# A change to a kernel

A Trainium2 kernel in raw Bass. Each change is traced through the code before it is run; then its result is given, and at the end why.

## The inputs

From the reference program:

~~~python
kernel_name = 'mk_cond_seq_d4_seqx_r8_7ae296'
~~~

The reference program's inputs, by name, type and shape:

~~~text
x: float32 [32, 128, 144]
cond_1152: float32 [32, 144]
L0_cond_g1: float32 [1]
L0_cond_g2: float32 [1]
L0_cond_qkv_w: float32 [432, 144]
L0_cond_qkv_b: float32 [432]
L0_cond_qg: float32 [1]
L0_cond_kg: float32 [1]
L0_cond_proj_w: float32 [144, 144]
L0_cond_proj_b: float32 [144]
L0_cond_fc1_w: float32 [576, 144]
L0_cond_fc1_b: float32 [576]
L0_cond_fc2_w: float32 [144, 576]
L0_cond_fc2_b: float32 [144]
L0_cond_ada_w: float32 [864, 144]
L0_cond_ada_b: float32 [864]
L1_cond_w_qkv: float32 [144, 432]
L1_cond_b_qkv: float32 [432]
L1_cond_w_proj: float32 [144, 144]
L1_cond_b_proj: float32 [144]
L1_cond_w_fc1: float32 [144, 576]
L1_cond_b_fc1: float32 [576]
L1_cond_w_fc2: float32 [576, 144]
L1_cond_b_fc2: float32 [144]
L1_cond_w_ada: float32 [144, 864]
L1_cond_b_ada: float32 [864]
L2_cond_qkv_w: float32 [144, 432]
L2_cond_qkv_b: float32 [432]
L2_cond_out_w: float32 [144, 144]
L2_cond_out_b: float32 [144]
L2_cond_w1: float32 [144, 576]
L2_cond_b1: float32 [576]
L2_cond_w2: float32 [576, 144]
L2_cond_b2: float32 [144]
L2_cond_ada_w: float32 [144, 864]
L2_cond_ada_b: float32 [864]
L3_cond_qkv_w: float32 [144, 432]
L3_cond_qkv_b: float32 [432]
L3_cond_proj_w: float32 [144, 144]
L3_cond_proj_b: float32 [144]
L3_cond_fc1_w: float32 [144, 576]
L3_cond_fc1_b: float32 [576]
L3_cond_fc2_w: float32 [576, 144]
L3_cond_fc2_b: float32 [144]
L3_cond_ada_w: float32 [144, 864]
L3_cond_ada_b: float32 [864]
~~~

## The kernel

This version passes the check below. Parts that the changes do not touch are left out, as marked.

~~~python
from contextlib import ExitStack
import concourse.bass as bass
from concourse import mybir
F32 = mybir.dt.float32
BF16 = mybir.dt.bfloat16
ALU = mybir.AluOpType
ACT = mybir.ActivationFunctionType
AX_X = mybir.AxisListType.X
LAYERS = 4
FLOW = "aaat"
KINDS = "a" * LAYERS
SEQS, TOK, DIM = 32, 128, 144
HEADS = 16
HD = DIM // HEADS
HIDDEN = 4 * DIM
REM = DIM - 128
COPIES = 7
REM_ROWS = COPIES * REM
MID_ROW, LOW_ROW, BIAS_ROW = 64, 96, 48
GB = 4
GT = GB * TOK
H1_BUFS = 3
GROUPS = SEQS // GB
NG = LAYERS * GROUPS
QKM = 96
QKT = 2 * DIM // QKM
FCT = 5
FCM = [128, 128, 128, 128, 64]
Q_PARTS = (0, 0, 0, 1, 1, 2)
K_PARTS = (1, 0, 2, 0, 1, 0)
PARTS = len(Q_PARTS) * HD
HALF = 64
MASK_ROW = PARTS
MAX_ROW = HALF - 2
MASKED = -1e20
BLOCKS, SAME = 16, TOK // 16
STACK_LOADS = 4
PIECES = 8
LAST_STORE = 4 * 3 - 1
O_ROW = 96
CH = 4
CHUNKS = HEADS // CH
STEPS = GB * CHUNKS
CHUNK_ORDER = (0, 2, 1, 3)
PBUFS = 4
def layer_of(g):
    return g // GROUPS
def flow_of(g):
    return FLOW[layer_of(g)]
def place_of(i):
    b, k = divmod(i, CHUNKS)
    return b, CHUNK_ORDER[k]
def first_seq(g):
    return (g % GROUPS) * GB
def ok(g):
    return 0 <= g < NG
def flow_is(g, flow):
    return ok(g) and flow_of(g) == flow
def normed_heads(g):
    return ok(g) and layer_of(g) == 0
USES = {
# ... lines 62 to 72 left out
}
for _i in range(STEPS):
    USES[f"S{_i}"] = ("score", _i % 2, "max_done", _i)
for _T in range(QKT):
    USES[f"Q{_T}"] = ("score", 0, "qk_taken", _T)
    USES[f"X{_T}"] = ("score", (0, 1, 1)[_T], "qk_scaled", _T)
BANK = {name: use[:2] for name, use in USES.items()}
def uses_of(g):
    J, L, M, P, Q = g + 1, g + 2, g + 3, g - 1, g - 2
    scores = {pair: [(f"S{2 * pair}", of), (f"S{2 * pair + 1}", of)] for pair, of in
              ((0, J), (1, J), (2, J), (3, J), (4, J), (5, g), (6, g), (7, g))}
    t, late = flow_is(J, "t"), normed_heads(L)
    order = [("T2_0", Q), ("OD2", P), ("Q1", L), ("T2_1", Q)]
    order += scores[5] + ([("V1", g)] if flow_is(g, "a") else []) + ([("V0", J)] if t else [])
    order += [("Q2", L), ("OD3", P), ("mT2", g)] + ([("V1", J)] if t else [])
    order += [("F0", Q), ("F1", Q)] + scores[6] + [("F2", Q), ("F3", Q)] + scores[7] + [("F4", Q)]
# ... lines 89 to 94 left out
BODIES = range(-3, NG + 3)
USE_BEFORE = {}
# ... lines 97 to 101 left out
W_COLS = 3 * DIM + HIDDEN
ONES = 8
CONSTS = 4 + 1 + QKM // HEADS + 2 + 1 + 1
MASKS = 6 + 2 + 3
PER_GROUP = {
    "exp_table": 1, "gelu_table": 1,
    "n1_stats": GB, "n1_aggr": GB, "n1_var": 3, "n1_rstd": 1, "n1_ready": GB + 1,
    "n2_stats": GB, "n2_aggr": GB, "n2_var": 3, "n2_rstd": 1, "n2_ready": GB + 1,
    "h1_parts": 4, "h2_parts": 4,
    "t1_done": 2, "t2_done": 2,
    "h1_ready": 8, "h2_ready": 8,
    "qk_done": QKT, "qk_taken": QKT, "qk_high": QKT, "qk_mid": QKT, "qk_low": QKT,
    "v_done": 2, "v_ready": 2,
    "score_done": STEPS, "max_done": STEPS, "max_high": GB, "max_low": GB,
    "mT_done": GB, "mT_copied": GB,
    "st_done": STEPS, "exp_done": STEPS, "pv_done": STEPS,
    "o_copied": GB, "o_tok_done": GB, "o_recip": GB, "o_normed": GB, "o_flip_done": GB, "oT_ready": GB,
    "proj_done": 2, "proj_gated": 2, "x_attn": 2,
    "fc1_done": FCT, "gelu_ready": FCT, "fc2_done": 2, "mlp_gated": 2, "x_mlp": 2,
    "mods1": 2, "mods2": 2,
    "v_mixed": 4, "ordered_q": PIECES // 2, "ordered_q_late": PIECES // 2, "ordered_k": PIECES,
    "qk_rest": QKT, "qk_sq": QKT, "norm_done": 1, "norm_max": 1, "norm_ln": 1, "norm_exp": 1, "norm_y2": 1, "norm_t": 1,
    "norm_y": 1, "spread_done": QKT, "qk_scaled": QKT,
}
PER_GROUP_DMA = {"parts_stored": 4 * 3, "stack_loaded": STACK_LOADS, "m_loaded0": 2, "m_loaded1": 2, "m_loaded2": 2,
                 "m_loaded3": 2, "gates0_loaded": 1, "gates1_loaded": 1,
                 "v_stored": GB, "v_loaded": 1}
TOKEN_ONLY = {"v_mixed", "ordered_q", "ordered_q_late", "ordered_k", "v_stored", "v_loaded"}
FIRST_TOKEN_GROUP = FLOW.index("t") * GROUPS
GELU = [ACT.Gelu_apprx_tanh, ACT.Gelu_apprx_tanh, ACT.Gelu_apprx_tanh, ACT.Gelu]
def blocks_kernel(nc, t, out):
    ctx = ExitStack()
    with ctx:
        def sb(name, shape, dt=F32):
            return ctx.enter_context(nc.sbuf_tensor(name, shape, dt))
        def ps(name):
            return ctx.enter_context(nc.psum_tensor(name, [128, 512], F32))
        x = sb("x", [128, SEQS, DIM])
        w_h = [sb(f"w_h{l}", [128, W_COLS]) for l in range(LAYERS)]
        w_h_rem = [sb(f"w_h_rem{l}", [128, W_COLS], BF16) for l in range(LAYERS)]
        w_o = [sb(f"w_o{l}", [128, DIM]) for l in range(LAYERS)]
        w_o_rem = [sb(f"w_o_rem{l}", [128, DIM]) for l in range(LAYERS)]
        w_f2 = [sb(f"w_f2{l}", [128, FCT, DIM]) for l in range(LAYERS)]
        mod_main = sb("mod_main", [128, LAYERS, 4, SEQS])
        mod_rem = sb("mod_rem", [REM_ROWS, LAYERS, 4, SEQS])
# ... lines 147 to 169 left out
        HALF_STACK = HEADS * GT // 2 // 2
# ... lines 171 to 234 left out
        stack_dram = [nc.dram_tensor(f"stack_dram{i}", [2, HALF, HEADS, GT], BF16, kind="Internal").ap() for i in range(2)]
        gates_dram = nc.dram_tensor("gates_dram", [LAYERS, 2, SEQS, DIM], F32, kind="Internal").ap()
        v_dram = nc.dram_tensor("v_dram", [2, HEADS, GT // 2, HD], F32, kind="Internal").ap()
        S = {name: ctx.enter_context(nc.semaphore(name)) for name in [*PER_GROUP, *PER_GROUP_DMA]}
        setup = {name: ctx.enter_context(nc.semaphore("set_" + name)) for name in (
# ... lines 240 to 242 left out
        def need(eng, name, g, k):
            unit, n = (1, PER_GROUP[name]) if name in PER_GROUP else (16, PER_GROUP_DMA[name])
            if name in TOKEN_ONLY:
                g = g - FIRST_TOKEN_GROUP
            value = unit * (n * g + k + 1)
            if value > 0 and g < NG:
                eng.wait_ge(S[name], value)
        def bank_of(use):
            at, i = BANK[use]
            return banks[at][i]
        def rows_of(g, b):
            return x[:, first_seq(g) + b, :]
        def pair_of(g, h):
            at = first_seq(g) + 2 * h
            return x[:, at:at + 2, :].rearrange("p b n -> p (b n)")
        def columns_of(tile, flow, b):
            if flow == "a":
                return tile[:, b * TOK:(b + 1) * TOK].rearrange("p (t f e) -> p t f e", f=2, e=BLOCKS // 2)
            return tile[:, :].rearrange("p (f t b e) -> p b t f e", f=2, t=SAME, b=GB)[:, b]
        def by_halves(tile):
            return tile.rearrange("p (t f e) -> p t f e", f=2, e=BLOCKS // 2)
        def score_columns(s, g, c, b, j, rows):
            at = c // 2 * HALF
            room = stack[g % 2][s][at:at + rows, :]
            e = (CH * c + j) % (HEADS // 2)
            if flow_of(g) == "a":
                return room.rearrange("p (h n) -> p h n", h=HEADS // 2)[:, e, b * TOK:(b + 1) * TOK]
            return room.rearrange("p (e n) -> p e n", n=TOK)[:, b * (BLOCKS // 2) + e, :]
        def piece_of(g, s, k):
            n = 2 * BLOCKS // PIECES
            return (stack[g % 2][s].rearrange("p (c m) -> p c m", m=TOK)[:, k * n:(k + 1) * n, :],
                    stage[s].rearrange("p (m c) -> p c m", m=TOK)[:, k * n:(k + 1) * n, :])
        @block.sync
        def _(eng):
# ... lines 277 to 295 left out
            def load_gates(g, w):
                if not ok(g):
                    return
                need(eng, ("proj_gated", "mlp_gated")[w], g - 1, 1)
                at = first_seq(g)
                src = gates_dram[layer_of(g), w, at:at + GB].rearrange("b n -> (b n)")
                eng.dma_start(gates[:, w, :, :].rearrange("p b n -> p (b n)"), src.partition_broadcast(128))\
                   .then_inc(S[f"gates{w}_loaded"], 16)
            def store_parts(L):
                if not ok(L):
                    return
                for i, (part, ready) in enumerate(((part_high, "qk_high"), (part_mid, "qk_mid"),
                                                   (part_low, "qk_low"))):
                    need(eng, ready, L, QKT - 1)
                    if i == 0:
                        need(eng, "stack_loaded", L - 2, STACK_LOADS - 1)
                    for s, T, p0, p1 in ((0, 0, 0, QKM), (0, 1, 0, DIM - QKM), (1, 1, DIM - QKM, QKM), (1, 2, 0, QKM)):
                        copies = (Q_PARTS, K_PARTS)[s]
# ... lines 314 to 324 left out
                            eng.dma_start(dst, src).then_inc(S["parts_stored"], 16)
            def load_stack(L):
                if not ok(L):
                    return
                need(eng, "parts_stored", L, LAST_STORE)
                if flow_of(L) == "a":
                    if L == 1:
                        eng.wait_ge(setup["split"], 7 * LAYERS)
                    need(eng, "st_done", L - 2, STEPS - 1)
                    for s in range(2):
                        for f in range(2):
                            eng.dma_start(stack[L % 2][s][f * HALF:(f + 1) * HALF, :],
                                          stack_dram[L % 2][s, :, f * HEADS // 2:(f + 1) * HEADS // 2, :]
                                          .rearrange("r h n -> r (h n)")).then_inc(S["stack_loaded"], 16)
                    return
                need(eng, "ordered_q", L - 1, PIECES // 2 - 1)
                need(eng, "ordered_q_late", L - 1, PIECES // 2 - 1)
                need(eng, "ordered_k", L - 1, PIECES - 1)
                for s in range(2):
                    for f in range(2):
                        eng.dma_start(stage[s][f * HALF:(f + 1) * HALF, :].rearrange("r (h n) -> r h n", h=HEADS),
                                      stack_dram[L % 2][s, :, :, f * GT // 2:(f + 1) * GT // 2])\
                           .then_inc(S["stack_loaded"], 16)
            def mask_on(L):
                need(eng, "stack_loaded", L - 2, STACK_LOADS - 1)
                eng.dma_start(stack_dram[L % 2][0, MASK_ROW:MASK_ROW + SAME], mask_q[:, :]
                              .rearrange("p (o n) -> p o n", o=1).broadcast_to([SAME, HEADS, GT]))\
                   .then_inc(setup["mask_on"], 16)
                eng.wait_ge(setup["mask_on"], 16 * (L - FIRST_TOKEN_GROUP + 1))
            def store_values(J):
                if not flow_is(J, "t"):
                    return
                for i in range(GB):
                    need(eng, "v_ready", J, i // 2)
                    if i == 0:
                        need(eng, "v_loaded", J - 1, 0)
                    n = i % 2 * TOK
                    eng.dma_start(v_dram[i // 2, :, n:n + TOK, :].rearrange("h t d -> t h d"),
                                  v_tok[:, i, :].rearrange("p (h d) -> p h d", d=HD)).then_inc(S["v_stored"], 16)
            def load_values(J):
                if not flow_is(J, "t"):
                    return
                need(eng, "v_stored", J, GB - 1)
                need(eng, "v_mixed", J - 1, 3)
                eng.dma_start(v_mix[:, :, :].rearrange("p (f b) n -> p f (b n)", f=2),
                              v_dram.rearrange("f h t d -> f (h t d)").rearrange("f (r c) -> r f c", r=128))\
                   .then_inc(S["v_loaded"], 16)
            def load_max(g, b):
                if not flow_is(g, "a"):
                    return
                need(eng, "mT_copied", g, b)
                if b == 0:
                    need(eng, "stack_loaded", g, STACK_LOADS - 1)
                for f in range(2):
                    at = f * HALF
                    row = f * HALF + MAX_ROW
                    eng.dma_start(stack[g % 2][0][row:row + 2, :].rearrange("r (h n) -> r h n", n=GT)
                                  [:, :, b * TOK:(b + 1) * TOK], max_T[at:at + HEADS, b, :]).then_inc(S[f"m_loaded{b}"], 16)
            def store_out(g):
                if not ok(g) or layer_of(g) < LAYERS - 1:
                    return
                need(eng, "x_mlp", g, 1)
                at = first_seq(g)
                eng.dma_start(out[at:at + GB].rearrange("b t d -> t b d"), x[:, at:at + GB, :])\
                   .then_inc(setup["out"], 16)
            eng.wait_ge(setup["pads"], 64)
            eng.wait_ge(setup["mods_done"], LAYERS)
            def body(g):
                J, L = g + 1, g + 2
                if L in (FIRST_TOKEN_GROUP, FIRST_TOKEN_GROUP + 1):
                    mask_on(L)
                load_max(g, 2)
                store_values(J)
                if not normed_heads(L):
                    store_parts(L)
                load_max(g, 3)
                store_out(g - 3)
                load_gates(g, 0)
                load_values(J)
                load_max(J, 0)
                load_gates(g - 1, 1)
                if normed_heads(L) and not normed_heads(g + 3):
                    store_parts(L)
                load_max(J, 1)
                if normed_heads(L) and normed_heads(g + 3):
                    store_parts(L)
                load_stack(L)
# ... lines 412 to 415 left out
        def _(eng):
# ... lines 417 to 458 left out
            def mods_of(g, i):
                if not ok(g):
                    return
                need(eng, ("h1_ready", "h2_ready")[i], g - 1, 7)
                at = first_seq(g)
                name = ("mods1", "mods2")[i]
                eng.tensor_copy(mods[i][:, :, :], mod_main[:, layer_of(g), 2 * i:2 * i + 2, at:at + GB])\
                   .then_inc(S[name], 1)
                eng.tensor_copy(mods_rem[i][:, :, :], mod_rem[:, layer_of(g), 2 * i:2 * i + 2, at:at + GB])\
                   .then_inc(S[name], 1)
            def rstd_of(g, i):
                if not ok(g):
                    return
                need(eng, ("n1_var", "n2_var")[i], g, 2)
                need(eng, ("n1_ready", "n2_ready")[i], g - 1, GB - 1)
                eng.tensor_tensor(rstd[i][:, :], var[i][:, :], neg_half[:, :], ALU.pow)\
                   .then_inc(S[("n1_rstd", "n2_rstd")[i]], 1)
            def add_mlp(g, h):
                if not ok(g):
                    return
                need(eng, "mlp_gated", g, h)
                eng.tensor_tensor(pair_of(g, h), pair_of(g, h), gated[1][:, h, :], ALU.add).then_inc(S["x_mlp"], 1)
            def low(L, T):
                if not ok(L):
                    return
                need(eng, "qk_mid", L, T)
                if T == 0:
                    need(eng, "parts_stored", L - 1, LAST_STORE)
                eng.tensor_tensor(part_low[:, T, :], qk_rest[:, T, :], part_mid[:, T, :], ALU.subtract)\
                   .then_inc(S["qk_low"], 1)
            def order_keys(g, b):
                if not flow_is(g, "t"):
                    return
                need(eng, "stack_loaded", g, STACK_LOADS - 1)
                if b == 0:
                    need(eng, "st_done", g - 2, STEPS - 1)
                for k in (2 * b, 2 * b + 1):
                    eng.tensor_copy(*piece_of(g, 1, k)).then_inc(S["ordered_k"], 1)
            eng.wait_ge(setup["mods_kept"], 2 * LAYERS + 1)
            def body(g):
                J, L, M, P, Q = g + 1, g + 2, g + 3, g - 1, g - 2
                if not normed_heads(L):
                    low(L, 1)
                    low(L, 2)
                mods_of(P, 1)
                mods_of(M, 0)
                order_keys(J, 0)
                rstd_of(M, 0)
                order_keys(J, 1)
                add_mlp(Q, 0)
                rstd_of(P, 1)
                order_keys(J, 2)
                order_keys(J, 3)
                add_mlp(Q, 1)
                if normed_heads(L):
                    for T in range(QKT):
                        low(L, T)
                if not normed_heads(M):
                    low(M, 0)
            for g in BODIES:
                body(g)
        @block.scalar
        def _(eng):
            eng.wait_ge(setup["c"], 32)
            eng.activation(c_exp[:, 0, :], cT[:, :], ACT.Exp, scale=-1.0).then_inc(setup["c_exp"], 1)
            eng.activation(c_exp_rem[:, 0, :], cT_rem[0:REM, :], ACT.Exp, scale=-1.0)\
               .then_inc(setup["c_exp"], 1)
            for h in range(4):
                n = SEQS // 4
                eng.dma_start(x[:, h * n:(h + 1) * n, :], t["x"][h * n:(h + 1) * n].rearrange("b t d -> t b d"))\
# ... lines 529 to 544 left out
            for l in range(LAYERS):
                eng.wait_ge(setup["mods_done"], l + 1)
                eng.activation(gate_rows[:, l, :], mod_banks[l][1][0:SEQS, 0:2 * DIM], ACT.Copy if l else ACT.Tanh)\
                   .then_inc(setup["gates_kept"], 1)
            def first_use(name, g, func):
                need(eng, name, g - 1, 0)
                k = ("exp_table", "gelu_table").index(name)
                eng.activation(table_use[:, 1 + k:2 + k], table_use[:, 0:1], func).then_inc(S[name], 1)
            def modulated(g, i, h):
# ... lines 554 to 570 left out
                for b in (2 * h, 2 * h + 1):
                    c = (b % 2) * 256
                    eng.activation(columns_of((h1T[g % H1_BUFS], h2T)[i], flow, b), by_halves(bank[:, c:c + TOK]), ACT.Identity,
                                   bias=mods[i][:, 0, b:b + 1], scale=mods[i][:, 1, b:b + 1])\
                       .then_inc(S[("h1_ready", "h2_ready")[i]], 1)
            def exponentials(g, pair):
                if not ok(g):
                    return
                for i in (2 * pair, 2 * pair + 1):
                    need(eng, "st_done", g, i)
                    if i >= PBUFS:
                        need(eng, "pv_done", g, i - PBUFS)
                    else:
                        need(eng, "pv_done", g - 1, i - PBUFS + STEPS)
                    eng.activation(probs[:, i % PBUFS, :], st_bank[i % 2][:, :], ACT.Exp, scale=float(HD) ** -0.5)\
                       .then_inc(S["exp_done"], 1)
            def square(L, T):
                need(eng, "qk_taken", L, T)
                if T == 0:
                    need(eng, "qk_low", L - 1, QKT - 1)
                eng.activation(qk_sq[:, T, :], qk_raw[:, T, :], ACT.Square).then_inc(S["qk_sq"], 1)
            def norm_log(L):
                need(eng, "norm_max", L, 0)
                eng.activation(norm_t[:, 0, :], norm2, ACT.Ln).then_inc(S["norm_ln"], 1)
            def norm_root(L):
                need(eng, "norm_ln", L, 0)
                eng.activation(norm_y[:, 0, :], norm_t[:, 0, :], ACT.Exp, scale=-0.5)\
                   .then_inc(S["norm_exp"], 1)
            def high(L, T):
                if not ok(L):
                    return
                if T == 0:
                    need(eng, "parts_stored", L - 1, LAST_STORE)
                if normed_heads(L):
                    need(eng, "qk_scaled", L, T)
                    src = qk_raw[:, T, :]
                else:
                    need(eng, "qk_done", L, T)
                    src = bank_of(f"Q{T}")[0:QKM, :]
                eng.activation(part_high[:, T, :], src, ACT.Copy).then_inc(S["qk_high"], 1)
            def values(J, h):
                need(eng, "v_done", J, h)
                bank = bank_of(f"V{h}")[:, 0:2 * DIM]
                if flow_of(J) == "t":
                    need(eng, "v_stored", J - 1, GB - 1)
                    eng.activation(v_tok[:, 2 * h:2 * h + 2, :].rearrange("p b n -> p (b n)"), bank, ACT.Copy)\
                       .then_inc(S["v_ready"], 1)
                    return
                need(eng, "pv_done", J - 1, 8 * h + 7)
                eng.activation(v_aug[:, 2 * h:2 * h + 2, :, 0:HD],
                               bank.rearrange("p (b h d) -> p b h d", b=2, d=HD), ACT.Copy)\
                   .then_inc(S["v_ready"], 1)
            def mixed_values(J, h):
                if not flow_is(J, "t"):
                    return
                need(eng, "v_loaded", J, 0)
                need(eng, "pv_done", J - 1, 8 * h + 7)
                n = BLOCKS // 2
                for f in range(2):
                    src = v_mix[:, 2 * f:2 * f + 2, :].rearrange("p i n -> p (i n)").rearrange("p (b e d) -> p b e d", b=GB, d=HD)
                    eng.activation(v_aug[:, 2 * h:2 * h + 2, f * n:(f + 1) * n, 0:HD], src[:, 2 * h:2 * h + 2], ACT.Copy)\
                       .then_inc(S["v_mixed"], 1)
            def order_queries(g, b):
                if not flow_is(g, "t"):
                    return
                need(eng, "stack_loaded", g, STACK_LOADS - 1)
                if b == 2:
                    need(eng, "st_done", g - 2, STEPS - 1)
                for k in (2 * b, 2 * b + 1):
                    out_piece, in_piece = piece_of(g, 0, k)
                    eng.activation(out_piece, in_piece, ACT.Copy).then_inc(S["ordered_q_late"], 1)
            def copy_max(g, b):
                if not ok(g):
                    return
                need(eng, "mT_done", g, b)
                if g and flow_of(g - 1) == "a":
                    need(eng, f"m_loaded{b}", g - 1, 1)
                else:
                    need(eng, "st_done", g - 1, (b + 1) * CHUNKS - 1)
                n = HALF + HEADS
                eng.activation(max_T[0:n, b, :], bank_of(f"mT{b}").bitcast(BF16)[0:n, 0:TOK], ACT.Copy)\
                   .then_inc(S["mT_copied"], 1)
            def copy_o(g, b):
                if not ok(g):
                    return
                need(eng, "pv_done", g, (b + 1) * CHUNKS - 1)
                if b >= 2:
                    need(eng, "o_tok_done", g, b - 2)
                else:
                    need(eng, "o_tok_done", g - 1, b + 2)
                eng.activation(o_feat[:, b % 2, :], o_bank[b % 2][:, :], ACT.Copy).then_inc(S["o_copied"], 1)
            def copy_oT(g, b):
                if not ok(g):
                    return
                need(eng, "o_flip_done", g, b)
                need(eng, "proj_done", g - 1, b // 2)
                bank = bank_of(f"OD{b}")
                eng.activation(oT_rem[O_ROW:O_ROW + REM, b * TOK:(b + 1) * TOK],
                               bank[O_ROW:O_ROW + REM, TOK:2 * TOK], ACT.Copy)
                eng.activation(oT[:, b * TOK:(b + 1) * TOK], bank[:, 0:TOK], ACT.Copy).then_inc(S["oT_ready"], 1)
            def gelus(g, tiles):
                if not ok(g):
                    return
                need(eng, "fc2_done", g - 1, 1)
                for T in tiles:
                    need(eng, "fc1_done", g, T)
                    m = FCM[T]
                    eng.activation(gelu[0:m, T, :], bank_of(f"F{T}")[0:m, :], GELU[layer_of(g)])\
                       .then_inc(S["gelu_ready"], 1)
# ... lines 680 to 683 left out
            def body(g):
                J, L, M, P, Q = g + 1, g + 2, g + 3, g - 1, g - 2
# ... lines 686 to 695 left out
                modulated(Q, 1, 1)
                if flow_is(g, "a"):
                    values(g, 1)
                if flow_is(J, "t"):
                    values(J, 0)
                copy_oT(P, 3)
# ... lines 702 to 704 left out
                exponentials(g, 2)
                if flow_is(J, "t"):
                    values(J, 1)
                if ok(Q):
                    first_use("gelu_table", Q, GELU[layer_of(Q)])
                gelus(Q, (0, 1))
                copy_o(g, 0)
                gelus(Q, (2,))
                if late:
                    for T in range(QKT):
                        square(L, T)
                gelus(Q, (3, 4))
                if late:
                    norm_log(L)
                if ok(Q):
                    first_use("exp_table", Q, ACT.Exp)
                exponentials(g, 3)
                if late:
                    norm_root(L)
                copy_max(g, 3)
                exponentials(g, 4)
                copy_oT(g, 0)
                copy_o(g, 1)
                modulated(M, 0, 0)
                exponentials(g, 5)
                modulated(M, 0, 1)
                if flow_is(J, "a"):
                    values(J, 0)
                order_queries(J, 2)
                copy_max(J, 0)
                exponentials(g, 6)
                if late:
                    high(L, 0)
                    high(L, 1)
                copy_oT(g, 1)
                copy_o(g, 2)
                order_queries(J, 3)
                exponentials(g, 7)
                if late:
                    high(L, 2)
                if not normed_heads(M):
                    high(M, 0)
                copy_max(J, 1)
            for g in BODIES:
                body(g)
        @block.vector
        def _(eng):
            eng.memset(stage_room[:, :], 0.0).then_inc(setup["stage_clear"], 1)
            for l in range(LAYERS):
                eng.memset(w_o_rem[l][:, :], 0.0).then_inc(setup["stage_clear"], 1)
            eng.memset(oT_rem[0:O_ROW, :], 0.0).then_inc(setup["ones"], 1)
            for buf in (*h1T_rem, h2T_rem, oT_rem[O_ROW:128]):
                eng.memset(buf[:, :], 1.0).then_inc(setup["ones"], 1)
            eng.memset(gelu[64:128, FCT - 1, :], 1.0).then_inc(setup["ones"], 1)
            eng.memset(table_use[:, :], 0.0).then_inc(setup["ones"], 1)
            eng.memset(v_aug[:, :, :, :], 1.0).then_inc(setup["ones"], 1)
            eng.wait_ge(setup["c_exp"], 2)
            eng.tensor_scalar(c_exp[:, 1, :], c_exp[:, 0, :], 1.0, None, ALU.add).then_inc(setup["silu"], 1)
            eng.tensor_scalar(c_exp_rem[:, 1, :], c_exp_rem[:, 0, :], 1.0, None, ALU.add).then_inc(setup["silu"], 1)
            eng.memset(silu_rem[:, :], 1.0).then_inc(setup["silu"], 1)
            eng.wait_ge(setup["silu"], 3)
# ... lines 766 to 780 left out
            def statistics(g, i):
                if not ok(g):
                    return
                pre = ("n1", "n2")[i]
                if i == 0:
                    need(eng, "x_mlp", g - GROUPS, 1)
                else:
                    need(eng, "x_attn", g, 1)
                need(eng, pre + "_ready", g - 1, GB - 1)
                for b in range(GB):
                    eng.bn_stats(stats[i][:, b, :], rows_of(g, b)).then_inc(S[pre + "_stats"], 1)
                need(eng, pre + "_stats", g, GB - 1)
                for b in range(GB):
                    eng.bn_aggr(moments[i][:, b, :], stats[i][:, b, :]).then_inc(S[pre + "_aggr"], 1)
                need(eng, pre + "_aggr", g, GB - 1)
                if layer_of(g) == 0:
                    eng.tensor_tensor(mean_sq[i][:, 0, :], moments[i][:, :, 0], moments[i][:, :, 0], ALU.mult)\
                       .then_inc(S[pre + "_var"], 1)
                    need(eng, pre + "_var", g, 0)
                    eng.tensor_tensor(mean_sq[i][:, 1, :], mean_sq[i][:, 0, :], moments[i][:, :, 1], ALU.add)\
                       .then_inc(S[pre + "_var"], 1)
                    need(eng, pre + "_var", g, 1)
                    eng.tensor_scalar(var[i][:, :], mean_sq[i][:, 1, :], float(DIM), 1e-24, ALU.mult, ALU.max)\
                       .then_inc(S[pre + "_var"], 1)
                else:
                    eng.tensor_scalar(var[i][:, :], moments[i][:, :, 1], 1e-6, None, ALU.add)\
                       .then_inc(S[pre + "_var"], 3)
# ... lines 808 to 848 left out
            def raw(L, T):
                need(eng, "qk_done", L, T)
                need(eng, "qk_high", L - 1, T)
                need(eng, "qk_rest", L - 1, T)
                eng.tensor_copy(qk_raw[:, T, :], bank_of(f"Q{T}")[0:QKM, :]).then_inc(S["qk_taken"], 1)
            def norm_floor(L):
                need(eng, "norm_done", L, 0)
                need(eng, "norm_y", L - 1, 0)
                eng.tensor_scalar(norm2, bank_of("N")[0:2 * HEADS, :], 1e-24, None, ALU.max)\
                   .then_inc(S["norm_max"], 1)
            def newton_square(L):
                need(eng, "norm_exp", L, 0)
                eng.tensor_tensor(norm_t[:, 1, :], norm_y[:, 0, :], norm_y[:, 0, :], ALU.mult)\
                   .then_inc(S["norm_y2"], 1)
            def newton(L):
                need(eng, "norm_y2", L, 0)
                eng.scalar_tensor_tensor(out=norm_t[:, 0, :], in0=norm_t[:, 1, :], scalar=-0.5,
                                         in1=norm2, op0=ALU.mult, op1=ALU.mult)\
                   .then_inc(S["norm_t"], 1)
                need(eng, "norm_t", L, 0)
                need(eng, "spread_done", L - 1, QKT - 1)
                eng.scalar_tensor_tensor(out=norm_y[:, 1, :], in0=norm_t[:, 0, :], scalar=1.5,
                                         in1=norm_y[:, 0, :], op0=ALU.add, op1=ALU.mult)\
                   .then_inc(S["norm_y"], 1)
            def fit(L, T):
                need(eng, "spread_done", L, T)
                need(eng, "qk_sq", L, T)
                eng.tensor_tensor(qk_raw[:, T, :], qk_raw[:, T, :], bank_of(f"X{T}")[0:QKM, :], ALU.mult)\
                   .then_inc(S["qk_scaled"], 1)
# ... lines 878 to 894 left out
            def mid_or_raw(L, T):
                if normed_heads(L):
                    raw(L, T)
                else:
                    mid(L, T)
            def maxima_of(g, pair):
                if not ok(g):
                    return
                for i in (2 * pair, 2 * pair + 1):
                    b, c = place_of(i)
                    need(eng, "score_done", g, i)
                    if c == 0:
                        need(eng, "max_low", g - 1, b)
                    eng.tensor_reduce(maxima[:, b, CH * c:CH * c + CH],
                                      bank_of(f"S{i}")[:, :].rearrange("p (h k) -> p h k", h=CH), AX_X, ALU.max)\
                       .then_inc(S["max_done"], 1)
            def split_max(g, b):
                if not ok(g):
                    return
                need(eng, "max_done", g, (b + 1) * CHUNKS - 1)
                need(eng, "mT_done", g - 1, b)
                parts = max_parts[:, b, :].rearrange("p (f r) -> p f r", f=2)[:, :, 0:HEADS]\
                    .rearrange("p f (i h) -> p f i h", i=2)
                full = maxima[:, b, :].rearrange("p (f h) -> p f h", f=2)
                eng.tensor_copy(parts[:, :, 0, :], full).then_inc(S["max_high"], 1)
                need(eng, "max_high", g, b)
                eng.tensor_tensor(parts[:, :, 1, :], full, parts[:, :, 0, :], ALU.subtract).then_inc(S["max_low"], 1)
            def divide(g, b):
                if not ok(g):
                    return
                need(eng, "o_tok_done", g, b)
                o = o_bank[b % 2][:, :].rearrange("p (h r) -> p h r", r=32)
                before = (g, b - 2) if b >= 2 else (g - 1, b + 2)
                need(eng, "o_normed", *before)
                need(eng, "o_flip_done", *before)
                eng.reciprocal(o_recip[:, b % 2, :].rearrange("p (h r) -> p h r", r=1), o[:, :, HD:HD + 1])\
                   .then_inc(S["o_recip"], 1)
                need(eng, "o_recip", g, b)
                eng.tensor_tensor(o_tok[:, b % 2, :].rearrange("p (h d) -> p h d", d=HD), o[:, :, 0:HD],
                                  o_recip[:, b % 2, :].rearrange("p (h r) -> p h r", r=1)
                                  .broadcast_to([128, HEADS, HD]), ALU.mult).then_inc(S["o_normed"], 1)
            def order_queries(g, b):
                if not flow_is(g, "t"):
                    return
                need(eng, "stack_loaded", g, STACK_LOADS - 1)
                if b == 0:
                    need(eng, "st_done", g - 2, STEPS - 1)
                for k in (2 * b, 2 * b + 1):
                    eng.tensor_copy(*piece_of(g, 0, k)).then_inc(S["ordered_q"], 1)
            def residual(g, h, which):
                if not ok(g):
                    return
                done, gated_name, x_name, use = (
                    ("proj_done", "proj_gated", "x_attn", "PJ"), ("fc2_done", "mlp_gated", "x_mlp", "M"))[which]
                need(eng, done, g, h)
                if h == 0:
                    need(eng, f"gates{which}_loaded", g, 0)
                need(eng, x_name, g - 1, h)
                if which == 0:
                    need(eng, "x_mlp", g - GROUPS, h)
                    need(eng, "n1_ready", g, GB - 1)
                else:
                    need(eng, "n2_ready", g, GB - 1)
                eng.tensor_tensor(gated[which][:, h, :], bank_of(f"{use}{h}")[:, 0:2 * DIM],
                                  gates[:, which, 2 * h:2 * h + 2, :].rearrange("p b n -> p (b n)"), ALU.mult)\
                   .then_inc(S[gated_name], 1)
            def add_attention(g, h):
                if not ok(g):
                    return
                need(eng, "proj_gated", g, h)
                eng.tensor_tensor(pair_of(g, h), pair_of(g, h), gated[0][:, h, :], ALU.add).then_inc(S["x_attn"], 1)
# ... lines 966 to 1003 left out
            eng.wait_ge(setup["pads"], 64)
            def body(g):
                J, L, M, P, Q = g + 1, g + 2, g + 3, g - 1, g - 2
                late = normed_heads(L)
                if ok(L):
                    mid_or_raw(L, 1)
                if normed_heads(J) and late:
                    mid(J, 2)
                maxima_of(g, 5)
                divide(P, 3)
                split_max(g, 2)
                last_parts(Q, 1)
                if ok(L):
                    mid_or_raw(L, 2)
                order_queries(J, 0)
                maxima_of(g, 6)
                statistics(M, 0)
                maxima_of(g, 7)
                split_max(g, 3)
                if late:
                    norm_floor(L)
                residual(P, 1, 0)
                add_attention(P, 1)
                maxima_of(J, 0)
                divide(g, 0)
                normalise(M, 0)
                order_queries(J, 1)
                residual(Q, 0, 1)
                if late:
                    newton_square(L)
                maxima_of(J, 1)
                if late:
                    newton(L)
                split_max(J, 0)
                if not late:
                    statistics(P, 1)
                maxima_of(J, 2)
                divide(g, 1)
                if late:
                    fit(L, 0)
                    fit(L, 1)
                    statistics(P, 1)
                maxima_of(J, 3)
                if late:
                    normalise(P, 1)
                last_parts(M, 0)
                residual(Q, 1, 1)
                if late:
                    mid(L, 0)
                    fit(L, 2)
                    if normed_heads(M):
                        raw(M, 0)
                split_max(J, 1)
                if not late:
# ... lines 1058 to 1072 left out
        def _(eng):
            turn = iter([use for g in BODIES for use in uses_of(g)])
            def take(use, g):
                assert next(turn) == (use, g), (use, g)
                before = USE_BEFORE[use, g]
                if before is not None:
                    _, _, name, k = USES[before[0]]
                    need(eng, name, before[1], k)
                return bank_of(use)
# ... lines 1082 to 1099 left out
            def flip_rows(g, i, h):
                if not ok(g):
                    return
                need(eng, ("n1_ready", "n2_ready")[i], g, GB)
                bank = take(("T1_", "T2_")[i] + str(h), g)
                for b in (0, 1):
                    src = normed[i][:, 2 * h + b, :]
                    eng.transpose(bank[:, b * 256:b * 256 + TOK], src[:, 0:128], ident[:, :])
                    ins = eng.transpose(bank[0:REM_ROWS, b * 256 + TOK:(b + 1) * 256],
                                        normed_last[i][:, 2 * h + b, :], ident[:, :])
                ins.then_inc(S[("t1_done", "t2_done")[i]], 1)
            def queries_keys(L, T):
                if not ok(L):
                    return
                l = layer_of(L)
                cols = slice(W_QK + T * QKM, W_QK + (T + 1) * QKM)
                need(eng, "h1_ready", L, 7)
                bank = take(f"Q{T}", L)[0:QKM, :]
                eng.matmul(bank, w_h[l][:, cols], h1T[L % H1_BUFS][:, :], start=True, stop=False)
                need(eng, "h1_parts", L, 3)
                eng.matmul(bank, w_h_rem[l][:, cols], h1T_rem[L % H1_BUFS][:, :], start=False, stop=True)\
                   .then_inc(S["qk_done"], 1)
            def head_norms(L):
                bank = take("N", L)
                for T in range(QKT):
                    need(eng, "qk_sq", L, T)
                    ins = eng.matmul(bank[0:2 * HEADS, :], pick[:, T, :], qk_sq[:, T, :], start=T == 0, stop=T == QKT - 1)
                ins.then_inc(S["norm_done"], 1)
            def spread_norms(L, T):
                need(eng, "norm_y", L, 0)
                eng.matmul(take(f"X{T}", L)[0:QKM, :], spread[:, T * QKM:(T + 1) * QKM], norm_y[:, 1, :],
                           start=True, stop=True).then_inc(S["spread_done"], 1)
            def values(J, h):
                bank = take(f"V{h}", J)
                l = layer_of(J)
                for b in range(2):
                    tok = slice((2 * h + b) * TOK, (2 * h + b + 1) * TOK)
                    o = bank[:, b * DIM:(b + 1) * DIM]
                    cols = slice(W_V, W_V + DIM)
                    eng.matmul(o, h1T[J % H1_BUFS][:, tok], w_h[l][:, cols], start=True, stop=False)
                    ins = eng.matmul(o, h1T_rem[J % H1_BUFS][:, tok], w_h_rem[l][:, cols], start=False, stop=True)
                ins.then_inc(S["v_done"], 1)
            def scores(g, pair):
                if not ok(g):
                    return
                steps = (2 * pair, 2 * pair + 1)
                if flow_of(g) == "t" and pair % 2 == 0:
                    need(eng, "ordered_q" if pair < 4 else "ordered_q_late", g, pair % 4 + 1)
                    need(eng, "ordered_k", g, pair + 1)
                elif pair == 0:
                    need(eng, "stack_loaded", g, STACK_LOADS - 1)
                bank = [take(f"S{i}", g) for i in steps]
                for j in range(CH):
                    for i in steps:
                        b, c = place_of(i)
                        ins = eng.matmul(bank[i % 2][:, j * TOK:(j + 1) * TOK],
                                         score_columns(0, g, c, b, j, MAX_ROW), score_columns(1, g, c, b, j, MAX_ROW),
                                         start=True, stop=True)
                        if j == CH - 1:
                            ins.then_inc(S["score_done"], 1)
            def flip_max(g, b):
                if not ok(g):
                    return
                need(eng, "max_low", g, b)
                n = HALF + HEADS
                eng.transpose(take(f"mT{b}", g).bitcast(BF16)[0:n, 0:TOK], max_parts[:, b, 0:n], ident_b[:, :])\
                   .then_inc(S["mT_done"], 1)
            def shifted_scores(g, pair):
                if not ok(g):
                    return
                steps = (2 * pair, 2 * pair + 1)
                b = steps[0] // CHUNKS
                if pair % 2 == 0 and flow_of(g) == "a":
                    need(eng, f"m_loaded{b}", g, 1)
                elif pair % 2 == 0:
                    need(eng, "mT_copied", g, b)
                for i in steps:
                    if i >= 2:
                        need(eng, "exp_done", g, i - 2)
                    else:
                        need(eng, "exp_done", g - 1, i - 2 + STEPS)
                for j in range(CH):
                    for i in steps:
# ... lines 1183 to 1185 left out
                        if j == CH - 1 and flow_of(g) == "a":
                            ins.then_inc(S["st_done"], 1)
                    for i in steps if flow_of(g) == "t" else ():
                        b, c = place_of(i)
# ... lines 1190 to 1193 left out
                        if j == CH - 1:
                            ins.then_inc(S["st_done"], 1)
            def weighted_values(g, pair):
                if not ok(g):
                    return
                for i in (2 * pair, 2 * pair + 1):
                    b, c = place_of(i)
                    need(eng, "exp_done", g, i)
                    if c == 0:
                        if flow_of(g) == "a":
                            need(eng, "v_ready", g, b // 2)
                        else:
                            need(eng, "v_mixed", g, 2 * (b // 2) + 1)
                        if b >= 2:
                            need(eng, "o_normed", g, b - 2)
# ... lines 1209 to 1215 left out
            def o_to_tokens(g, b):
                if not ok(g):
                    return
                need(eng, "o_copied", g, b)
                for c in range(CHUNKS):
                    ins = eng.transpose(o_bank[b % 2][:, c * TOK:(c + 1) * TOK],
                                        o_feat[:, b % 2, c * TOK:(c + 1) * TOK], ident[:, :])
                ins.then_inc(S["o_tok_done"], 1)
            def flip_o(g, b):
                if not ok(g):
                    return
                need(eng, "o_normed", g, b)
                src = o_tok[:, b % 2, :]
                bank = take(f"OD{b}", g)
                eng.transpose(bank[:, 0:TOK], src[:, 0:128], ident[:, :])
                eng.transpose(bank[0:O_ROW + REM, TOK:2 * TOK], src[:, 128 - O_ROW:DIM], ident[:, :])\
                   .then_inc(S["o_flip_done"], 1)
            def project(g, h):
                if not ok(g):
                    return
                need(eng, "oT_ready", g, 2 * h + 1)
                bank = take(f"PJ{h}", g)
                l = layer_of(g)
                for b in range(2):
                    tok = slice((2 * h + b) * TOK, (2 * h + b + 1) * TOK)
                    o = bank[:, b * DIM:(b + 1) * DIM]
                    eng.matmul(o, oT[:, tok], w_o[l][:, :], start=True, stop=False)
                    ins = eng.matmul(o, oT_rem[:, tok], w_o_rem[l][:, :], start=False, stop=True)
                ins.then_inc(S["proj_done"], 1)
# ... lines 1245 to 1279 left out
            def body(g):
                J, L, M, P, Q = g + 1, g + 2, g + 3, g - 1, g - 2
                late, tokens = normed_heads(L), flow_is(J, "t")
                shifted_scores(g, 0)
                weighted_values(P, 7)
# ... lines 1285 to 1291 left out
                o_to_tokens(P, 3)
                if flow_is(g, "a"):
                    values(g, 1)
                if tokens:
# ... lines 1296 to 1327 left out
                o_to_tokens(g, 1)
                if flow_is(J, "a"):
                    values(J, 0)
                if late:
# ... lines 1332 to 1356 left out
def kernel(**inputs):
# ... lines 1358 to 1389 left out
    for name, a in arrays.items():
        a = np.ascontiguousarray(a)
        feeds[f"in_{name}"] = a
        aps[name] = nc.dram_tensor(f"in_{name}", a.shape, mybir.dt.from_np(a.dtype), kind="ExternalInput").ap()
    out = nc.dram_tensor("out_x", (SEQS, TOK, DIM), F32, kind="ExternalOutput").ap()
# ... lines 1395 to 1398 left out
~~~

## The check

Each version is built for the chip and then run in the instruction-level simulator with its race detector on. The run must end, and the outputs must be finite and agree with the reference within bounds. A version can fail by a data race, a semaphore race, a deadlock, NaN or inf, wrong values, a read of memory that it has not written, or a refusal by the build. The simulator fills memory that was never written with NaN and refuses most reads of bytes that still belong to an earlier tile.

## Change 1, to the kernel above

~~~diff
--- before.py
+++ after.py
@@ -119,14 +119,14 @@
     "proj_done": 2, "proj_gated": 2, "x_attn": 2,
     "fc1_done": FCT, "gelu_ready": FCT, "fc2_done": 2, "mlp_gated": 2, "x_mlp": 2,
     "mods1": 2, "mods2": 2,
-    "v_mixed": 4, "ordered_q": PIECES // 2, "ordered_q_late": PIECES // 2, "ordered_k": PIECES,
+    "v_mixed": 4, "ordered_q": PIECES // 2, "ordered_q_late": PIECES // 2, "ordered_k_even": PIECES // 2, "ordered_k_odd": PIECES // 2,
     "qk_rest": QKT, "qk_sq": QKT, "norm_done": 1, "norm_max": 1, "norm_ln": 1, "norm_exp": 1, "norm_y2": 1, "norm_t": 1,
     "norm_y": 1, "spread_done": QKT, "qk_scaled": QKT,
 }
 PER_GROUP_DMA = {"parts_stored": 4 * 3, "stack_loaded": STACK_LOADS, "m_loaded0": 2, "m_loaded1": 2, "m_loaded2": 2,
                  "m_loaded3": 2, "gates0_loaded": 1, "gates1_loaded": 1,
                  "v_stored": GB, "v_loaded": 1}
-TOKEN_ONLY = {"v_mixed", "ordered_q", "ordered_q_late", "ordered_k", "v_stored", "v_loaded"}
+TOKEN_ONLY = {"v_mixed", "ordered_q", "ordered_q_late", "ordered_k_even", "ordered_k_odd", "v_stored", "v_loaded"}
 FIRST_TOKEN_GROUP = FLOW.index("t") * GROUPS
 GELU = [ACT.Gelu_apprx_tanh, ACT.Gelu_apprx_tanh, ACT.Gelu_apprx_tanh, ACT.Gelu]
 def blocks_kernel(nc, t, out):
@@ -339,7 +339,8 @@
                     return
                 need(eng, "ordered_q", L - 1, PIECES // 2 - 1)
                 need(eng, "ordered_q_late", L - 1, PIECES // 2 - 1)
-                need(eng, "ordered_k", L - 1, PIECES - 1)
+                need(eng, "ordered_k_even", L - 1, PIECES // 2 - 1)
+                need(eng, "ordered_k_odd", L - 1, PIECES // 2 - 1)
                 for s in range(2):
                     for f in range(2):
                         eng.dma_start(stage[s][f * HALF:(f + 1) * HALF, :].rearrange("r (h n) -> r h n", h=HEADS),
@@ -486,14 +487,6 @@
                     need(eng, "parts_stored", L - 1, LAST_STORE)
                 eng.tensor_tensor(part_low[:, T, :], qk_rest[:, T, :], part_mid[:, T, :], ALU.subtract)\
                    .then_inc(S["qk_low"], 1)
-            def order_keys(g, b):
-                if not flow_is(g, "t"):
-                    return
-                need(eng, "stack_loaded", g, STACK_LOADS - 1)
-                if b == 0:
-                    need(eng, "st_done", g - 2, STEPS - 1)
-                for k in (2 * b, 2 * b + 1):
-                    eng.tensor_copy(*piece_of(g, 1, k)).then_inc(S["ordered_k"], 1)
             eng.wait_ge(setup["mods_kept"], 2 * LAYERS + 1)
             def body(g):
                 J, L, M, P, Q = g + 1, g + 2, g + 3, g - 1, g - 2
@@ -502,13 +495,9 @@
                     low(L, 2)
                 mods_of(P, 1)
                 mods_of(M, 0)
-                order_keys(J, 0)
                 rstd_of(M, 0)
-                order_keys(J, 1)
                 add_mlp(Q, 0)
                 rstd_of(P, 1)
-                order_keys(J, 2)
-                order_keys(J, 3)
                 add_mlp(Q, 1)
                 if normed_heads(L):
                     for T in range(QKT):
@@ -639,6 +628,15 @@
                 for k in (2 * b, 2 * b + 1):
                     out_piece, in_piece = piece_of(g, 0, k)
                     eng.activation(out_piece, in_piece, ACT.Copy).then_inc(S["ordered_q_late"], 1)
+            def order_keys(g, b):
+                if not flow_is(g, "t"):
+                    return
+                need(eng, "stack_loaded", g, STACK_LOADS - 1)
+                if b == 1:
+                    need(eng, "st_done", g - 2, STEPS - 1)
+                for k in (2 * b, 2 * b + 1):
+                    out_piece, in_piece = piece_of(g, 1, k)
+                    eng.activation(out_piece, in_piece, ACT.Copy).then_inc(S["ordered_k_odd"], 1)
             def copy_max(g, b):
                 if not ok(g):
                     return
@@ -722,6 +720,7 @@
                 if late:
                     norm_root(L)
                 copy_max(g, 3)
+                order_keys(J, 1)
                 exponentials(g, 4)
                 copy_oT(g, 0)
                 copy_o(g, 1)
@@ -745,6 +744,7 @@
                 if not normed_heads(M):
                     high(M, 0)
                 copy_max(J, 1)
+                order_keys(J, 3)
             for g in BODIES:
                 body(g)
         @block.vector
@@ -941,6 +941,14 @@
                     need(eng, "st_done", g - 2, STEPS - 1)
                 for k in (2 * b, 2 * b + 1):
                     eng.tensor_copy(*piece_of(g, 0, k)).then_inc(S["ordered_q"], 1)
+            def order_keys(g, b):
+                if not flow_is(g, "t"):
+                    return
+                need(eng, "stack_loaded", g, STACK_LOADS - 1)
+                if b == 0:
+                    need(eng, "st_done", g - 2, STEPS - 1)
+                for k in (2 * b, 2 * b + 1):
+                    eng.tensor_copy(*piece_of(g, 1, k)).then_inc(S["ordered_k_even"], 1)
             def residual(g, h, which):
                 if not ok(g):
                     return
@@ -1018,6 +1026,7 @@
                 order_queries(J, 0)
                 maxima_of(g, 6)
                 statistics(M, 0)
+                order_keys(J, 0)
                 maxima_of(g, 7)
                 split_max(g, 3)
                 if late:
@@ -1037,6 +1046,7 @@
                 split_max(J, 0)
                 if not late:
                     statistics(P, 1)
+                order_keys(J, 2)
                 maxima_of(J, 2)
                 divide(g, 1)
                 if late:
@@ -1145,7 +1155,7 @@
                 steps = (2 * pair, 2 * pair + 1)
                 if flow_of(g) == "t" and pair % 2 == 0:
                     need(eng, "ordered_q" if pair < 4 else "ordered_q_late", g, pair % 4 + 1)
-                    need(eng, "ordered_k", g, pair + 1)
+                    need(eng, ("ordered_k_even", "ordered_k_odd")[pair // 2 % 2], g, pair // 4 * 2 + 1)
                 elif pair == 0:
                     need(eng, "stack_loaded", g, STACK_LOADS - 1)
                 bank = [take(f"S{i}", g) for i in steps]
~~~

### Trace

1. The hunks, in order.
 - `PER_GROUP`: `ordered_k` (8 per group) becomes `ordered_k_even` and `ordered_k_odd` (4 each).
 - `TOKEN_ONLY`: the same renaming.
 - `load_stack` (sync): one wait becomes two, both at index 3.
 - gpsimd: `order_keys` and its four calls go away.
 - scalar: a new `order_keys` with its st_done wait at `b == 1`, called for (J,1) after `copy_max(g, 3)` and (J,3) at the end of the body. It touches `stage[1]`, `stack[g % 2][1]` and `ordered_k_odd`.
 - vector: a new `order_keys` with its st_done wait at `b == 0`, called for (J,0) after `statistics(M, 0)` and (J,2) before `maxima_of(J, 2)`, with `ordered_k_even`.
 - PE `scores`: the wait picks a name by `pair // 2 % 2` and index `pair // 4 * 2 + 1`.

2. Names. `need` looks a name up in `PER_GROUP` and subtracts `FIRST_TOKEN_GROUP` when it is in `TOKEN_ONLY`. FLOW "aaat" and GROUPS = 8 give 24. Both new names are in both tables, and every printed use of `ordered_k` is replaced. Semaphores: the printed tables hold 66 + 10 = 76 after the change, one more than before. The set of setup semaphores is partly left out, but only one is added.

3. Counts. Group 24: vector makes pieces 0,1 (b=0) and then 4,5 (b=2), so even goes 1..4; scalar makes 2,3 and then 6,7, so odd goes 1..4. PE waits for g=24: pair 0 → even, index 1, value 2 (pieces 0,1). Pair 2 → `2//2%2=1`, odd, value 2 (pieces 2,3). Pair 4 → even, index 3, value 4 (pieces 4,5). Pair 6 → odd, value 4 (pieces 6,7). Group 28: values 18, 18, 20, 20. Group 31: 30, 30, 32, 32. Each semaphore has a single incrementing engine that issues its pieces in order.

4. Do the pieces match what the scores read? The stack is viewed as c of 32 columns blocks of 128, n = 2*16/8 = 4. Pieces 2b and 2b+1 cover c = 8b..8b+7. The token form of `score_columns` reads `b * (BLOCKS // 2) + e` with e in 0..7, which is the same range. `place_of` gives b = i // 4, and pairs 2b, 2b+1 hold steps 4b..4b+3. The odd pair follows its even pair on PE. Coverage is exact.

5. May a key copy overwrite a stack still being read? `stack[g % 2][1]` was last read by group g-2. Vector's first key copy, b=0, does `need(eng, "st_done", g - 2, STEPS - 1)`, and b=2 comes later in the same body. Scalar's first is b=1, with the same wait, and (J,3) comes later on that engine. All of a group's `score_done` steps come before its last shifted scores in PE order; the skill's TensorE page says matmuls complete in program order, so st_done at step 15 covers both kinds of reader. For J=24 and 25 the previous writers are the DMAs of groups 22 and 23; `stack_loaded` for J is the full total 16*(4J+4), reached only when every earlier load has finished too.

6. May the stage be overwritten by the next load? `load_stack(L)` waits `ordered_q`, `ordered_q_late`, even and odd, each at index 3 of L-1. For L=25 all are 4; for L=31, 28. Every reader of `stage[0]` and `stage[1]` is counted. For L=24 the value is 4*(-1)+4 = 0, so no wait, and no earlier ordered piece exists. Before, it was 8*(-1)+8 = 0 as well.

7. Are two engines writing `stack[...][1]` in conflict? Pieces 0,1,4,5 belong to vector and 2,3,6,7 to scalar, 512 disjoint columns each. A piece index always stays with one engine across groups, with step 5's wait between generations.

8. Legality. `activation(out_piece, in_piece, ACT.Copy)` and `tensor_copy(*piece_of(...))` are the forms already used for s=0; s=1 gives the same slice shape [128, 4, 128]. These are single-input SBUF copies on engines that read and write SBUF, with no start partition other than 0. No new space is taken.

9. The removed gpsimd waits: `stack_loaded` for J, and st_done of J-2. Did they protect other gpsimd work in layer 3? `rstd_of` waits on var and ready; `add_mlp` waits `mlp_gated`, which itself follows `n2_ready`; `low` waits `qk_mid` and `parts_stored`. `mods_of` waits only on scalar's ready, while `mods_rem` may be read in `last_parts`, whose body is left out. For mods1, `low(L, 2)` in the same body waits `qk_mid`, which needs `qk_done(L,2)`, which needs `h1_parts` of L = M-1. For mods2, `mid_or_raw(L, 2)` follows `last_parts(Q, 1)` on vector, so the same `low` covers it while L exists. In the last bodies the old key waits, on a stack load and scores of J-2, came after `mods_of(P, 1)` or in the previous body, before that `last_parts(Q, 1)` was issued. Neither wait names that event, so their removal takes no visible order away.

10. Does the later odd piece close a circle? `load_stack(g+1)` in sync body g-1 now waits `order_keys(g,3)`, at the very end of scalar body g-1. Ahead of it stand `exponentials(g-1, 7)`, `high(g+2, 0)` and `copy_max(g, 1)`. `high` wants `parts_stored` of g+1: `store_parts(g+1)` is in sync body g-1, before `load_stack`. Its last inputs come from `low(g+1, 1)` and `low(g+1, 2)` at the top of gpsimd body g-1. `copy_max(g,1)` wants `mT_done(g,1)` and either `m_loaded1` of g-1, issued in sync body g-2, or st_done(g-1, 7). `split_max(g,1)` is in vector body g-1. None of these needs the load being held back.

11. First consumers of stack_loaded(g+1) on vector and scalar: vector body g at `order_queries(J, 0)`, and scalar body g at `order_keys(J, 1)`. Both are after body g-1 on their engines. PE's `flip_max(g,1)` call lies in left-out lines; the printed scalar order puts its consumer in body g-1 and nothing printed makes it depend on vector past `order_queries(J, 0)` of body g. No cycle is visible.

12. Scalar (J,1) before `exponentials(g, 4)`: does PE wait for it too early? `scores(J, 2)` wants odd value 2. Scalar before that call needs `exponentials(g, 3)` and `copy_max(g, 3)`. In the printed part of `uses_of`, pair 7 of g and mT2 precede the end of the body; the exact slot of pair 2 of J is left out. But `maxima_of(J, 2)` comes after `maxima_of(J, 0)`, `divide(g, 0)` and `maxima_of(J, 1)` on vector, well past `split_max(g, 3)`, which feeds `copy_max(g, 3)`. `divide(g, 0)` depends on `copy_o(g, 0)`, which precedes (J,1) on scalar. The order is consistent.

13. Pair 6 of J is taken in body g+1 (`scores[6]` listed for g), and (J,3) ends scalar body g. Pair 4 of J is in body g; its keys come from vector (J,2), before `maxima_of(J, 2)`, so they never wait on pair 4's own maxima.

14. Weighing: counts, regions and both reuse directions are closed. The riskiest new access is scalar's (J,3) copy out of `stage[1]` against the next stage load, closed by `need(eng, "ordered_k_odd", L - 1, PIECES // 2 - 1)`. The remaining risk is a cycle through unprinted PE body lines. The forecast is a pass.

Verdict before the run: it passes the check (chance of passing: 88 in 100).

### Result

The version passed the check. It also gave the right result on a Trainium2 chip.

## Why change 1 passed

A near version deadlocked:

~~~text
DeadlockException: Deadlock detected!
simulate(): machine quiescent with 8 timeline(s) still parked — deadlock:
  Core 0: SP waits for DVE, DVE waits for SP.
  Core 0: SP is stuck at I-1016 (EventSemaphore, just before kernel.py:346): ordered_k_even (Sem153) is 0 and must be >= 96. DVE I-11830 (TensorCopy, kernel.py:951) would add 1, but comes 18 instructions after I-11807, where DVE is stuck; 31 more instructions would add to it. What has yet to be added would bring it only to 32.
[cut]
~~~

From that version to this one:

~~~diff
--- before.py
+++ after.py
@@ -127,5 +127,5 @@
                  "m_loaded3": 2, "gates0_loaded": 1, "gates1_loaded": 1,
                  "v_stored": GB, "v_loaded": 1}
-TOKEN_ONLY = {"v_mixed", "ordered_q", "ordered_q_late", "ordered_k", "v_stored", "v_loaded"}
+TOKEN_ONLY = {"v_mixed", "ordered_q", "ordered_q_late", "ordered_k_even", "ordered_k_odd", "v_stored", "v_loaded"}
 FIRST_TOKEN_GROUP = FLOW.index("t") * GROUPS
 GELU = [ACT.Gelu_apprx_tanh, ACT.Gelu_apprx_tanh, ACT.Gelu_apprx_tanh, ACT.Gelu]
~~~

The split gives keys two counters that only layer 3 raises. `need` computes `unit * (n * g + k + 1)` from the absolute group unless `if name in TOKEN_ONLY:` subtracts `FIRST_TOKEN_GROUP`, which is 24. The edited `TOKEN_ONLY` line holds both new names, so the sync wait before the first token load, group 24, becomes 4 * (-1) + 4 = 0 and is skipped.

The near version differs only there: it keeps `ordered_k` and lacks both new names. The same wait, for group 23 at index 3, becomes 4 * 23 + 4 = 96. The message shows it: `ordered_k_even` "is 0 and must be >= 96", and all that is still to be added brings only 32, which is 8 token groups times 4. The target can never be met.

The message also says DVE waits for SP, 18 instructions before I-11830, its first key copy. That wait is likely `need(eng, "stack_loaded", g, STACK_LOADS - 1)` in vector's `order_queries` for group 24, whose load SP never issued; the message does not name the pair. The deciding rule comes from the code's `need`, and the message confirms its numbers. With the base shifted, the producers' 4 increments per group match every printed target.

The trace in hindsight. The forecast was right. Step 2 decided it: both names in `PER_GROUP` and `TOKEN_ONLY`, with base 24. Step 6 gave the exact value, 0, that is 96 in the near version. Recounted: 76 semaphores; PE targets 2 and 4 for group 24, 18 and 20 for 28, 30 and 32 for 31; load waits 4 for L=25 and 28 for L=31.

Steps 10 to 12 rest partly on left-out PE lines, and step 9 on the unseen `last_parts`; its last bodies were argued only from the absence of a naming wait. The passing run settles the doubts about a cycle and a race for the simulator. The chip run shows a right result, though it does not prove that no race exists.

To carry over. When a semaphore raised only in late layers is split or renamed, check that each new name is in the set that shifts its group base, and compute the first wait before any increment exists as well as the largest total the producers can reach.
